# A change to a kernel

A Trainium2 kernel in raw Bass. Each change is traced through the code before it is run; then its result is given, and at the end why.

## The inputs

From the reference program:

~~~python
kernel_name = 'mk_gnn_resnorm_d1_gnn_r8_5acdc9'
~~~

The reference program's inputs, by name, type and shape:

~~~text
x: float32 [12500, 256]
src: int32 [200000]
dst: int32 [200000]
L0_gnn_Wk: float32 [256, 256]
L0_gnn_bk: float32 [256]
L0_gnn_Wq: float32 [256, 256]
L0_gnn_bq: float32 [256]
L0_gnn_Wv: float32 [256, 256]
L0_gnn_bv: float32 [256]
L0_gnn_Wa: float32 [256, 256]
L0_gnn_ba: float32 [256]
L0_gnn_rel_att: float32 [8, 32, 32]
L0_gnn_rel_msg: float32 [8, 32, 32]
L0_gnn_rel_pri: float32 [8]
L0_gnn_skip: float32 []
~~~

## The kernel

This version passes the check below. Parts that the changes do not touch are left out, as marked.

~~~python
from contextlib import ExitStack
import math
import concourse.bass as bass
from concourse import mybir
ALU = mybir.AluOpType
ACT = mybir.ActivationFunctionType
AX = mybir.AxisListType
F32 = mybir.dt.float32
I32 = mybir.dt.int32
P = 128
G = 17
C = P * G
BIG = 1e30
FAR = float(1 << 22)
EPS = 1e-5
PAIRS = [(g, min(2, G - g)) for g in range(0, G, 2)]
NQ = len(PAIRS)
FOURS = [(g, min(4, G - g)) for g in range(0, G, 4)]
NT = len(FOURS)
class Chunk:
    def __init__(self, turn, off):
        self.turn, self.off, self.par = turn, off, off % 2
    def done(self, per=1, credit=0, back=0):
        return self.turn * (2 * per) + ((self.off + 1) * per + credit - back)
    def landed(self, per=16):
        return self.turn * per + (self.off // 2 + 1) * per
    def number(self):
        return self.turn * 2 + self.off
    def next(self):
        return Chunk(self.turn, self.off + 1)
    def prev(self):
        return Chunk(self.turn, self.off - 1)
def gnn_program(nc, x, src, dst, Wk, bk, Wq, bq, Wv, bv, Wa, ba, rel_att, rel_msg, rel_pri, skip, out):
    N, D = x.shape
    E = src.shape[0]
    H, DK, _ = rel_att.shape
    HPB = P // DK
    assert D == 2 * P and H * DK == D and H == 8
    W = -(-N // P)
    ROWS = 125
    RC = E // ROWS
    assert ROWS * RC == E and W + 1 <= P
    J = E // C + 1
    SM = 2 * ((W + J + 6) // 2)
    WC = H * (DK + 1)
    WX = WC + H + 1
    assert SM <= 512
    TAIL = 16 * (-(-(4 * C + 16) // 16))
    EP = 1 + E + TAIL
    NPAIR = -(-N // (2 * P))
    PL = NPAIR // 2
    assert NPAIR == 2 * PL + 1
    with ExitStack() as ctx:
        def sb(name, shape, dt=F32):
            return ctx.enter_context(nc.sbuf_tensor(name, shape, dt))
        def sem(name):
            return ctx.enter_context(nc.semaphore(name))
        kv_dram = nc.dram_tensor("kv_rows", (N, 2 * D), F32, kind="Internal").ap()
        src_pad = nc.dram_tensor("src_pad", (EP,), I32, kind="Internal").ap()
        dst_pad = nc.dram_tensor("dst_pad", (EP,), I32, kind="Internal").ap()
        bank = [ctx.enter_context(nc.psum_tensor(f"bank{i}", [P, 512], F32)) for i in range(8)]
# ... lines 62 to 67 left out
        TAILT = ps_small[0:H, 0:P]
        HEADT = ps_small[0:H, P:2 * P]
        CARRYT = [ps_small[:, (k + 2) * P:(k + 3) * P] for k in range(2)]
        NMAX = ps_agg[:, WC:WX]
        ident = sb("ident", [P, P])
        wv = sb("wv", [P, G, WX])
        wl = bass.AP(wv, 0, [[G * WX, P], [2 * D, 4], [D, 2], [1, D]])
        rfold = sb("rfold", [P, 3, 2, P])
        bcol = sb("bcol", [P, 4, 2])
# ... lines 77 to 85 left out
        iota_n = sb("iota_n", [P, P])
        ends = sb("ends", [P, 2])
        padi = sb("padi", [16, 2 * (TAIL // 16)], I32)
        thr = sb("thr", [P, 4])
        row1 = sb("row1", [1, P], I32)
        rowf = sb("rowf", [1, P])
        ones = sb("ones", [P, P])
        tcol = sb("tcol", [P, 16])
        rowi = sb("rowi", [P, 1], I32)
        lower = sb("lower", [P, P])
        diff = sb("diff", [P, P])
        iota_s = sb("iota_s", [P, SM])
        iota_c = sb("iota_c", [P, J])
        lastw = sb("lastw", [P, 1])
        act_a = sb("act_a", [P, SM])
        act_b = sb("act_b", [P, SM])
        nb_t = sb("nb_t", [P, SM])
        base_t = sb("base_t", [P, SM])
        nw_t = sb("nw_t", [P, SM])
        base_i = sb("base_i", [1, SM], I32)
        nb_i = sb("nb_i", [1, SM + 1], I32)
        cnt_i = sb("cnt_i", [1, 1], I32)
        xt = sb("xt", [P, 2, 2, D])
        xT = sb("xT", [P, 2, 512])
        kvs = sb("kvs", [P, 2, 2, 2 * D])
        dst_l = sb("dst_l", [P, 2, G + 2], I32)
        src_l = sb("src_l", [P, 2, G], I32)
        rel = sb("rel", [P, 2, G + 2])
        nbc = sb("nbc", [P, 1])
        nwc = sb("nwc", [P, 2])
        off_w = sb("off_w", [P, G])
        gidx = sb("gidx", [P, 2, G], I32)
        kv = sb("kv", [P, 2, G, 2 * D])
        onehot = sb("onehot", [P, 2, G, P])
        onehotT = sb("onehotT", [P, 2, G, P])
        assert RC <= G * P
        cmp = onehotT[:, 0].rearrange("p g k -> p (g k)")
        drow = onehotT[:, 1].rearrange("p g k -> p (g k)").bitcast(I32)[:, 0:RC]
        same = sb("same", [P, G + 1])
        msk = sb("msk", [P, G + 1])
        runs = sb("runs", [P, 2, H * G + 1])
        headm = sb("headm", [P, 2, 2, G])
        lastedge = sb("lastedge", [P, 2, G])
        one_run = sb("one_run", [P, 1])
        link = sb("link", [P, 2])
        mlc = sb("mlc", [P, 2, H])
        mlT = sb("mlT", [H, 2, 2 * P])
        xw = sb("xw", [P, 2, D])
        xwT = sb("xwT", [P, D])
        qf = sb("qf", [P, 2, D])
        res = sb("res", [P, 2, D])
        prod = sb("prod", [P, 2, 4, D])
        score = sb("score", [P, H, G])
        fmax = sb("fmax", [P, H, G])
        xs = sb("xs", [P, P + 1])
        ys = sb("ys", [P, P + 1])
        bmax = sb("bmax", [P, H, G])
        tu = sb("tu", [P, 2, H, G])
        m2 = sb("m2", [P, 2, H])
        mrun = sb("mrun", [P, H])
        pres = sb("pres", [P, 1])
        dab = sb("dab", [P, 2, H])
# ... lines 148 to 185 left out
        xw_in = [sem("xw_in0"), sem("xw_in1")]
        e1_done = sem("e1_done")
        gat = [[sem(f"gat{b}_{q}") for q in range(NQ)] for b in range(2)]
        q_edge = sem("q_edge")
        q_used = sem("q_used")
        oh_dist = sem("oh_dist")
        oh_ready = sem("oh_ready")
# ... lines 193 to 223 left out
        dstep = sem("dstep")
        def bc(ap, axis, n):
            shape = list(ap.shape)
            return ap.unsqueeze(axis).to_broadcast(shape[:axis] + [n] + shape[axis:])
        def heads(ap):
            dims = " ".join("abc"[:len(ap.shape) - 1])
            return ap.rearrange(f"{dims} (h d) -> {dims} h d", h=H)
        def turns(eng):
            eng.wait_ge(tables, 1)
            return eng.value_load(cnt_i[0:1, 0:1], min_val=1, max_val=SM // 2 - 1)
        N_WTS = 16 * (4 + 4 + HPB + 1 + 2 * HPB)
        N_CONST = 12
        def rows2(t, base):
            d = t.shape[1]
            return bass.AP(t.tensor, base, [[2 * d, P], [d, 2], [1, d]])
        def rows1(t, base):
            return bass.AP(t.tensor, base, [[t.shape[1], P], [1, t.shape[1]]])
        STEP = 2 * P * D
        block = ctx.enter_context(nc.Block())
        @block.sync
        def _(sp):
            sp.dma_start(row1[0:1, 0:ROWS], bass.AP(dst.tensor, 0, [[RC, 1], [RC, ROWS]]),
                         allow_slow_non_contiguous=True).then_inc(row_in, 16)
            for k, wm in enumerate((Wk, Wv, Wq, Wa)):
                sp.dma_start(wl[:, k], wm.rearrange("(a p) i -> p a i", p=P)).then_inc(wts_in, 16)
            for k, bm in enumerate((bk, bv, bq, ba)):
                sp.dma_start(bcol[:, k], bm.rearrange("(a p) -> p a", p=P),
                             allow_slow_non_contiguous=True).then_inc(wts_in, 16)
            for q in range(HPB):
                sp.dma_start(pcol[DK * q:DK * q + DK, :],
                             bass.AP(rel_pri.tensor, q, [[0, DK], [HPB, 2]]),
                             allow_slow_non_contiguous=True).then_inc(wts_in, 16)
            sp.dma_start(skc[:, 0:1], bass.AP(skip.tensor, 0, [[0, P], [1, 1]])).then_inc(wts_in, 16)
            sp.wait_ge(rz, 1)
            for k, rm in enumerate((rel_att, rel_msg)):
                for q in range(HPB):
                    sp.dma_start(rfold[DK * q:DK * q + DK, k, :, DK * q:DK * q + DK],
                                 rm.rearrange("(a q) d e -> q d a e", q=HPB)[q]).then_inc(wts_in, 16)
            for k, (pad, arr) in enumerate(((dst_pad, dst), (src_pad, src))):
                sp.dma_start(pad[1:1 + E].rearrange("(a b) -> a b", a=16),
                             arr.rearrange("(a b) -> a b", a=16)).then_inc(pads_in, 16)
            sp.wait_ge(pad_tile, 2)
            for k, pad in enumerate((dst_pad, src_pad)):
                sp.dma_start(pad[0:1].rearrange("(a b) -> a b", a=1), padi[0:1, 0:1]).then_inc(pads_in, 16)
                sp.dma_start(pad[1 + E:EP].rearrange("(a b) -> a b", a=16),
                             padi[:, k * (TAIL // 16):(k + 1) * (TAIL // 16)]).then_inc(pads_in, 16)
            def load_tile(t, base):
                sp.wait_ge(x_T, t.done())
                sp.dma_start(xt[:, t.par], rows2(x, base)).then_inc(x_in[t.par], 16)
            load_tile(Chunk(0, 0), 0)
            load_tile(Chunk(0, 1), STEP)
            with sp.Fori(0, PL - 1) as i:
                for b in range(2):
                    x_next = sp.snap(i * (2 * STEP) + (b + 2) * STEP)
                    load_tile(Chunk(i, b + 2), x_next)
            load_tile(Chunk(PL, 0), (N - 2 * P) * D)
            n = turns(sp)
            sp.wait_ge(pads_in, 96)
            def load_chunk(c, s):
                first = sp.value_load(base_i[0:1, bass.ds(s, 1)], min_val=0, max_val=EP - C - 2)
                second = sp.snap(first + 1)
                node = sp.value_load(nb_i[0:1, bass.ds(s + 1, 1)], min_val=0, max_val=(N - P) * D)
                sp.wait_ge(e1_done, c.done())
                sp.nop(nofuse=True)
                sp.dma_start(dst_l[:, c.par], bass.AP(dst_pad.tensor, first, [[G, P], [1, G + 2]]))\
                    .then_inc(idx_in, 16)
                sp.dma_start(src_l[:, c.par], bass.AP(src_pad.tensor, second, [[G, P], [1, G]]))\
                    .then_inc(idx_in, 16)
                sp.wait_ge(res_done, c.done())
                sp.nop(nofuse=True)
                sp.dma_start(xw[:, c.par], rows1(x, node)).then_inc(xw_in[c.par], 16)
            def store_window(c, s):
                node = sp.value_load(nb_i[0:1, bass.ds(s, 1)], min_val=0, max_val=(N - P) * D)
                sp.wait_ge(fin_done, c.done(credit=2))
                sp.nop(nofuse=True)
                sp.wait_ge(out_done, c.done(per=16, credit=32))
                sp.nop(nofuse=True)
                sp.dma_start(rows1(out, node), outb[:, c.par]).then_inc(out_done, 16)
            load_chunk(Chunk(0, 0), 0)
            load_chunk(Chunk(0, 1), 1)
            with sp.Fori(0, n) as i:
                for b in range(2):
                    c = Chunk(i, b)
                    load_chunk(c.next().next(), 2 * i + b + 2)
                    store_window(c.prev(), 2 * i + b)
            store_window(Chunk(n, -1), 2 * n)
            sp.wait_ge(out_done, n * 32 + 48)
            sp.nop(nofuse=True)
        @block.gpsimd
        def _(pool):
            step = [0]
            def after(ins):
                step[0] += 1
                ins.then_inc(pool_step, 1)
                pool.wait_ge(pool_step, step[0])
# ... lines 319 to 325 left out
            pool.iota(thr[:, 0:1], pattern=[[0, 1]], base=0, channel_multiplier=P,
                      allow_small_or_imprecise_dtypes=True).then_inc(consts, 1)
            pool.iota(thr[:, 1:2], pattern=[[0, 1]], base=0, channel_multiplier=1,
                      allow_small_or_imprecise_dtypes=True).then_inc(consts, 1)
            pool.iota(iota_s[:, :], pattern=[[1, SM]], base=0, channel_multiplier=0,
                      allow_small_or_imprecise_dtypes=True).then_inc(consts, 1)
            pool.iota(iota_c[:, :], pattern=[[C, J]], base=C, channel_multiplier=0,
                      allow_small_or_imprecise_dtypes=True).then_inc(consts, 1)
            pool.iota(iota_n[:, :], pattern=[[1, P]], base=0, channel_multiplier=0,
                      allow_small_or_imprecise_dtypes=True).then_inc(consts, 1)
            after(pool.memset(lower[:, :], 1.0))
            pool.affine_select(out=lower[:, :], in_=lower[:, :], compare_op=ALU.is_gt, fill=0.0,
# ... lines 338 to 343 left out
            after(pool.memset(lastw[:, :], 0.0))
            pool.affine_select(out=lastw[:, :], in_=lastw[:, :], compare_op=ALU.not_equal, fill=1e6,
                               base=1 - W, pattern=[[0, 1]], channel_multiplier=1).then_inc(consts, 1)
            after(pool.memset(ends[:, :], 1.0))
            pool.affine_select(out=ends[:, 0:1], in_=ends[:, 0:1], compare_op=ALU.not_equal, fill=0.0,
                               base=0, pattern=[[0, 1]], channel_multiplier=1).then_inc(consts, 1)
            pool.affine_select(out=ends[:, 1:2], in_=ends[:, 1:2], compare_op=ALU.not_equal, fill=0.0,
                               base=1 - P, pattern=[[0, 1]], channel_multiplier=1).then_inc(consts, 1)
            pool.wait_ge(rows_idx, 1)
            pool.indirect_dma_start(out=drow[:, :], out_offset=None,
                                    in_=dst.rearrange("(a b) -> a b", b=RC),
                                    in_offset=bass.IndirectOffsetOnAxis(ap=rowi[:, 0:1], axis=0),
                                    bounds_check=ROWS - 1, oob_is_err=False).then_inc(drow_in, 16)
            for b in range(2):
                pool.memset(kv[:, b], 0.0).then_inc(kv_clear, 1)
            pool.wait_ge(kv_out[0], 16 * (PL + 2))
            pool.wait_ge(kv_out[1], 16 * (PL + 1))
            pool.wait_ge(kv_clear, 2)
            n = turns(pool)
            last_row = pool.to_reg(N - 1)
            def gather(c):
                pool.wait_ge(e1_done, c.done(credit=1))
                pool.nop(nofuse=True)
                for q, (g0, gn) in enumerate(PAIRS):
                    if q % 2 == 0:
                        pool.wait_ge(w_ready, c.done(per=NT, credit=q // 2 + 1, back=NT))
                        pool.nop(nofuse=True)
                    for g in range(g0, g0 + gn):
                        pool.indirect_dma_start(
                            out=kv[:, c.par, g, :], out_offset=None, in_=kv_dram,
                            in_offset=bass.IndirectOffsetOnAxis(ap=gidx[:, c.par, g:g + 1], axis=0),
                            bounds_check=last_row, oob_is_err=False).then_inc(gat[c.par][q], 16)
            def residual(c):
                pool.wait_ge(xw_in[c.par], c.landed())
                pool.wait_ge(win_T, c.done())
                pool.wait_ge(fin_done, c.done())
                pool.nop(nofuse=True)
                pool.tensor_scalar(res[:, c.par], xw[:, c.par], skc[:, 4:5], None, ALU.mult).then_inc(x_scaled, 1)
                pool.wait_ge(x_scaled, c.done())
                pool.nop(nofuse=True)
                pool.tensor_tensor(res[:, c.par], res[:, c.par], bab[:, :], ALU.add).then_inc(res_done, 1)
            gather(Chunk(0, 0))
            with pool.Fori(0, n) as i:
                for b in range(2):
                    gather(Chunk(i, b).next())
                    residual(Chunk(i, b))
        @block.tensor
        def _(pe):
            pe.wait_ge(consts, N_CONST)
            pe.wait_ge(tab_in, 1)
            nc.tensor.matmul(bank[0][:, 0:ROWS], ones[0:1, :], rowf[0:1, 0:ROWS], start=True, stop=True)\
                .then_inc(tab_mm, 1)
            pe.wait_ge(tab_in, 2)
            nc.tensor.matmul(bank[1][:, 0:1], diff[:, :], tcol[:, 2:3], start=True, stop=True).then_inc(tab_mm, 1)
            pe.wait_ge(tab_in, 3)
            nc.tensor.matmul(bank[2][:, 0:1], lower[0:W, :], tcol[0:W, 4:5], start=True, stop=True)
            nc.tensor.matmul(bank[2][:, 1:2], ones[0:W, :], tcol[0:W, 4:5], start=True, stop=True)\
                .then_inc(tab_mm, 1)
            pe.wait_ge(tab_in, 4)
            nc.tensor.matmul(bank[3][:, 0:SM], cmp[0:W, 0:P], act_a[0:W, :], start=True, stop=True)
            nc.tensor.matmul(bank[4][:, 0:SM], cmp[0:W, P:2 * P], act_a[0:W, :], start=True, stop=True)\
                .then_inc(tab_mm, 1)
            pe.wait_ge(tables, 1)
            pe.wait_ge(wts_in, N_WTS)
            pe.wait_ge(fold_in, 1)
            for k in range(4):
                for a in range(2):
                    r = rfold[:, k, a] if k < 3 else ident[:, :]
                    for kh in range(2):
                        nc.tensor.matmul(bank[2 * k][:, kh * D + a * P:kh * D + (a + 1) * P],
                                         wl[:, k, a, kh * P:(kh + 1) * P], r, start=True, stop=True)
                    last = nc.tensor.matmul(bank[2 * k + 1][:, a * P:(a + 1) * P], bwide[:, k, a], r,
                                            start=True, stop=True)
                last.then_inc(fold_mm, 1)
            def transpose_x(t):
                pe.wait_ge(x_in[t.par], t.landed())
                pe.wait_ge(x_Tc, t.done())
                for j in range(2):
                    for kh in range(2):
                        last = nc.tensor.transpose(bank[t.par][:, (2 * j + kh) * P:(2 * j + kh + 1) * P],
                                                   xt[:, t.par, j, kh * P:(kh + 1) * P], ident[:, :])
                last.then_inc(x_T, 1)
            def project(t):
                pe.wait_ge(x_Tc, t.done(credit=2))
                pe.wait_ge(kv_add, t.done())
                for j in range(2):
                    for kh in range(2):
                        last = nc.tensor.matmul(bank[2 + 2 * t.par + j][:, :],
                                                xT[:, t.par, (2 * j + kh) * P:(2 * j + kh + 1) * P],
                                                wkv[:, kh], start=(kh == 0), stop=(kh == 1))
                last.then_inc(kv_mm, 1)
# ... lines 435 to 442 left out
            def window_q_T(c):
                pe.wait_ge(xw_in[c.par], c.landed())
                pe.wait_ge(q_done, c.done(credit=1))
                for kh in range(2):
                    last = nc.tensor.transpose(ps_win[:, kh * P:(kh + 1) * P], xw[:, c.par, kh * P:(kh + 1) * P],
                                               ident[:, :])
                last.then_inc(win_T, 1)
            def window_q_mm(c):
                pe.wait_ge(win_Tc, c.done())
                for kh in range(2):
                    last = nc.tensor.matmul(ps_win[:, D:2 * D], xwT[:, kh * P:(kh + 1) * P], wq[:, kh],
                                            start=(kh == 0), stop=(kh == 1))
                last.then_inc(win_q, 1)
            def spread_q(c, q):
                if q == 0:
                    pe.wait_ge(q_done, c.done(credit=2))
                pe.wait_ge(q_used, c.done(per=NQ, credit=q + 1, back=NQ))
                g0, gn = PAIRS[q]
                if g0 % 4 == 0:
                    pe.wait_ge(oh_Tc, c.done(per=NT, credit=2 + g0 // 4 + 1, back=NT))
                for g in range(g0, g0 + gn):
                    last = nc.tensor.matmul(ps_q[(c.par + q) % 2][:, (g - g0) * D:(g - g0 + 1) * D],
                                            onehotT[:, c.par, g], qf[:, c.par], start=True, stop=True)
                last.then_inc(q_edge, 1)
            def transpose_onehots(c, t):
                g0, gn = FOURS[t]
                pe.wait_ge(oh_ready, c.done(per=NT, credit=t + 1, back=NT))
                if t == NT - 1:
                    pe.wait_ge(masks_ready, c.done())
                pe.wait_ge(oh_Tc, c.done(per=NT, credit=t + 1, back=NT))
                for g in range(g0, g0 + gn):
                    last = nc.tensor.transpose(ps_t[(c.par + t) % 2][:, (g - g0) * P:(g - g0 + 1) * P],
# ... lines 475 to 480 left out
            def finish_T(c):
                pe.wait_ge(tn_ready, c.done(credit=1))
                for kh in range(2):
                    last = nc.tensor.transpose(ps_fin[:, kh * P:(kh + 1) * P], tn[:, kh * P:(kh + 1) * P],
                                               ident[:, :])
                last.then_inc(tn_T, 1)
            def finish_mm(c):
                pe.wait_ge(tn_Tc, c.done(credit=1))
                for kh in range(2):
                    last = nc.tensor.matmul(ps_fin[:, D:2 * D], tT[:, kh * P:(kh + 1) * P], wa[:, kh],
                                            start=(kh == 0), stop=(kh == 1))
                last.then_inc(y_mm, 1)
            def aggregate(c, q):
                if q % 2 == 0:
                    pe.wait_ge(w_ready, c.done(per=NT, credit=NT + q // 2 + 1))
                g0, gn = PAIRS[q]
                for g in range(g0, g0 + gn):
                    last = nc.tensor.matmul(ps_agg[:, 0:WX], onehot[:, c.par, g], wv[:, g],
                                            start=(g == 0), stop=(g == G - 1))
                if q % 2 == 1 or q == NQ - 1:
                    last.then_inc(agg_done, 1)
# ... lines 502 to 548 left out
        def _(act):
            act.wait_ge(wts_in, N_WTS)
            nc.scalar.activation(skc[:, 1:2], skc[:, 0:1], ACT.Exp, scale=-1.0).then_inc(skip_exp, 1)
            def copy_xT(t):
                act.wait_ge(x_T, t.done(credit=2))
                act.wait_ge(kv_mm, t.done())
                nc.scalar.activation(xT[:, t.par], bank[t.par][:, :], ACT.Copy).then_inc(x_Tc, 1)
            def store_tile(t, base):
                act.wait_ge(kv_add, t.done(credit=2))
                act.dma_start(rows2(kv_dram, base), kvs[:, t.par]).then_inc(kv_out[t.par], 16)
# ... lines 559 to 566 left out
            def copy_xwT(c):
                act.wait_ge(win_T, c.done())
                nc.scalar.activation(xwT[:, :], ps_win[:, 0:D], ACT.Copy).then_inc(win_Tc, 1)
            def copy_onehotT(c, t):
                g0, gn = FOURS[t]
                act.wait_ge(oh_T, c.done(per=NT, credit=t + 1, back=NT))
                src_bank = ps_t[(c.par + t) % 2]
                if t == NT - 1:
                    nc.scalar.activation(mlT[:, c.par], src_bank[0:H, 2 * P:4 * P], ACT.Copy).then_inc(mask_T, 1)
                nc.scalar.activation(onehotT[:, c.par, g0:g0 + gn].rearrange("p g k -> p (g k)"),
                                     src_bank[:, 0:gn * P], ACT.Copy).then_inc(oh_Tc, 1)
            def one_hots(c, t):
                g0, gn = FOURS[t]
                for g in range(g0, g0 + gn):
                    last = nc.scalar.activation(onehot[:, c.par, g], iota_n[:, :], ACT.Abs,
                                                bias=rel[:, c.par, g + 1:g + 2])
                last.then_inc(oh_dist, 1)
                act.wait_ge(oh_dist, c.done(per=NT, credit=t + 1, back=NT))
                group = onehot[:, c.par, g0:g0 + gn].rearrange("p g k -> p (g k)")
                nc.scalar.activation(group, group, ACT.Relu, scale=-1.0, bias=ones[:, 0:1]).then_inc(oh_ready, 1)
            def copy_tT(c):
                act.wait_ge(tn_T, c.done(credit=1))
                nc.scalar.activation(tT[:, :], ps_fin[:, 0:D], ACT.Copy).then_inc(tn_Tc, 1)
            def statistics(c):
                act.wait_ge(yy_ready, c.done(credit=1))
                nc.scalar.activation(scratch[:, :], yy[:, :], ACT.Copy, accum_out=ln[:, 0:1]).then_inc(ln_step, 1)
                act.wait_ge(ln_step, c.done(per=4, credit=1))
                nc.scalar.activation(ln[:, 1:2], ln[:, 0:1], ACT.Copy, scale=-1.0 / D).then_inc(ln_step, 1)
                act.wait_ge(ln_step, c.done(per=4, credit=2))
                nc.scalar.activation(scratch[:, :], yy[:, :], ACT.Square, bias=ln[:, 1:2],
                                     accum_out=ln[:, 2:3]).then_inc(ln_step, 1)
                act.wait_ge(ln_step, c.done(per=4, credit=3))
                nc.scalar.activation(ln[:, 3:4], ln[:, 2:3], ACT.Ln, bias=eps_c[:, :], scale=1.0 / D)\
                    .then_inc(ln_step, 1)
                act.wait_ge(ln_step, c.done(per=4, credit=4))
                nc.scalar.activation(ln[:, 4:5], ln[:, 3:4], ACT.Exp, scale=-0.5).then_inc(rs_ready, 1)
            def merge_factors(c):
                act.wait_ge(dab_ready, c.done(credit=1))
                nc.scalar.activation(ab[:, :, :], dab[:, :, :], ACT.Exp).then_inc(ab_ready, 1)
            def weights(c):
                act.wait_ge(d_ready, c.done())
                nc.scalar.activation(heads(wv[:, :, 0:WC])[:, :, :, DK], dexp[:, :, :], ACT.Exp)\
                    .then_inc(ex_ready, 1)
            def layer_norm(c):
                act.wait_ge(norm_ready, c.done(credit=1))
                act.wait_ge(out_done, c.done(per=16, credit=16))
                nc.scalar.activation(outb[:, c.par], yy[:, :], ACT.Identity, scale=ln[:, 8:9], bias=ln[:, 9:10])\
                    .then_inc(fin_done, 1)
            c0 = Chunk(0, 0)
            copy_xwT(c0)
            act.wait_ge(e1_done, c0.done(credit=1))
            for t in range(NT):
                if t == 2:
                    copy_xwT(c0.next())
                one_hots(c0, t)
                copy_onehotT(c0, t)
            act.wait_ge(e1_done, c0.next().done(credit=1))
            for t in range(4):
                one_hots(c0.next(), t)
# ... lines 626 to 628 left out
            with act.Fori(0, n) as i:
                for b in range(2):
                    c = Chunk(i, b)
                    prev, next1, next2 = c.prev(), c.next(), c.next().next()
                    def next_one_hots(c, t):
                        act.wait_ge(agg_done, c.done(per=NT, credit=t + 1, back=NT))
                        one_hots(c, t)
                    merge_factors(prev)
# ... lines 637 to 642 left out
                    statistics(prev)
                    act.wait_ge(e1_done, next2.done(credit=1))
                    next_one_hots(next2, 0)
                    copy_xwT(next2)
# ... lines 647 to 657 left out
        def _(v):
            step = [0]
            def after(ins):
                step[0] += 1
                ins.then_inc(dve_setup, 1)
                v.wait_ge(dve_setup, step[0])
# ... lines 664 to 693 left out
            after(v.scalar_tensor_tensor(out=act_a[:, :], in0=iota_s[:, :], scalar=tcol[:, 5:6], in1=act_b[:, :],
                                        op0=ALU.is_ge, op1=ALU.subtract))
            after(v.scalar_tensor_tensor(out=tcol[:, 7:8], in0=tcol[:, 5:6], scalar=-float(C), in1=tcol[:, 2:3],
                                        op0=ALU.mult, op1=ALU.add))
            after(v.tensor_scalar(cmp[:, 0:P], ones[:, :], tcol[:, 0:1], None, ALU.mult))
# ... lines 699 to 706 left out
            after(v.tensor_copy(nb_t[:, :], bank[3][:, 0:SM]))
            after(v.scalar_tensor_tensor(out=base_t[:, :], in0=iota_s[:, :], scalar=float(C), in1=bank[4][:, 0:SM],
                                        op0=ALU.mult, op1=ALU.add))
            after(v.tensor_copy(base_i[0:1, :], base_t[0:1, :]))
            after(v.memset(nb_i[0:1, 0:1], 0))
            after(v.tensor_scalar(nb_i[0:1, 1:SM + 1], nb_t[0:1, :], float(D), None, ALU.mult))
            after(v.memset(nw_t[:, :], -3 * BIG))
            after(v.tensor_tensor(nw_t[:, 1:SM], nb_t[:, 1:SM], nb_t[:, 0:SM - 1], ALU.is_equal))
# ... lines 715 to 722 left out
            for k, (s, by) in enumerate(((x_T, 2), (x_Tc, 2), (kv_mm, 2), (kv_out[0], 16), (kv_out[1], 16),
                          (kv_add, 2), (e1_done, 1), (q_done, 2), (res_done, 2), (out_done, 32),
                          (w_ready, 2 * NT), (q_used, 2),
                          (oh_Tc, 2), (agg_done, 2 * NT), (fin_done, 1))):
                v.memset(cell[:, k:k + 1], 0.0).then_inc(s, by)
# ... lines 728 to 743 left out
            after(v.tensor_scalar(skc[:, 4:5], skc[:, 3:4], -1.0, 2.0, ALU.mult, ALU.add))
            for k, (wt, off, bt) in enumerate(((wkv, 0, bkv), (wkv, D, bkv), (wq, 0, bqb), (wa, 0, bab))):
                v.wait_ge(fold_mm, k + 1)
                folded = bank[2 * k][:, :].rearrange("p (a c) -> p a c", a=2)
                if k < 3:
                    after(v.tensor_copy(wt[:, :, off:off + D], folded))
                    last = v.tensor_copy(bt[:, off:off + D], bank[2 * k + 1][:, 0:D])
                else:
                    after(v.tensor_scalar(wt[:, :, :], folded, skc[:, 3:4], None, ALU.mult))
                    last = v.tensor_scalar(bt[:, :], bank[2 * k + 1][:, 0:D], skc[:, 3:4], None, ALU.mult)
                last.then_inc(fold_cp, 1)
            def add_bias(t):
                v.wait_ge(kv_mm, t.done(credit=2))
                v.wait_ge(kv_out[t.par], t.landed())
                for j in range(2):
                    last = v.tensor_tensor(kvs[:, t.par, j], bank[2 + 2 * t.par + j][:, :], bkv[:, :], ALU.add)
                last.then_inc(kv_add, 1)
            with v.Fori(0, PL) as i:
                for b in range(2):
                    add_bias(Chunk(i, b))
            add_bias(Chunk(PL, 0))
            def lapped(ins):
                count[0] += 1
                ins.then_inc(dstep, 1)
                return count[0]
            def settle(c, k):
                v.wait_ge(dstep, c.done(per=K_DVE, credit=STEPS0 + k, back=K_DVE))
            def dlink(c, ins):
                settle(c, lapped(ins))
            mark = {}
            def edges_a(c):
                mark["nbc"] = lapped(v.tensor_copy(nbc[:, :], nb_t[:, bass.ds(c.number(), 1)]))
            def edges_b(c, at):
                v.wait_ge(idx_in, c.done(per=32))
                settle(at, mark["nbc"])
                mark["rel"] = lapped(v.tensor_scalar(rel[:, c.par], dst_l[:, c.par], nbc[:, :], -1.0,
                                                     ALU.subtract, ALU.mult))
            def edges_c(c, at):
                settle(at, mark["rel"])
                mark["off_w"] = lapped(v.tensor_scalar(off_w[:, :], rel[:, c.par, 1:G + 1], -float(P), FAR,
                                                       ALU.is_le, ALU.mult))
            def edges_d(c, at):
                settle(at, mark["off_w"])
                v.tensor_tensor(gidx[:, c.par], off_w[:, :], src_l[:, c.par], ALU.add).then_inc(e1_done, 1)
            def edges_in(c, at):
                edges_a(c)
                edges_b(c, at)
                edges_c(c, at)
                edges_d(c, at)
            def window_start(c):
                lapped(v.tensor_copy(nwc[:, c.par:c.par + 1], nw_t[:, bass.ds(c.number(), 1)]))
            def masks_a(c):
                p = c.par
                lapped(v.tensor_tensor(headm[:, p], bc(rel[:, p, 1:G + 1], 1, 2), bc(rel[:, p, 1:G + 1:G - 1], 2, G),
                                       ALU.is_equal))
                mark["same"] = lapped(v.tensor_tensor(same[:, :], rel[:, p, 1:G + 2], rel[:, p, 0:G + 1],
                                                      ALU.is_equal))
            def masks_b(at):
                settle(at, mark["same"])
                mark["ends"] = lapped(v.tensor_tensor(same[:, 0:G + 1:G], same[:, 0:G + 1:G], ends[:, :], ALU.mult))
            def masks_c(c, at):
                settle(at, mark["ends"])
                lapped(v.tensor_scalar(lastedge[:, c.par], same[:, 1:G + 1], -1.0, 1.0, ALU.mult, ALU.add))
                mark["msk"] = lapped(v.tensor_scalar(msk[:, :], same[:, :], BIG, -BIG, ALU.mult, ALU.add))
            def masks_d(c, at):
                settle(at, mark["msk"])
                lapped(v.tensor_scalar(link[:, :], msk[:, 0:G + 1:G], -BIG, None, ALU.add))
                lapped(v.tensor_reduce(one_run[:, :], msk[:, 1:G], AX.X, ALU.min))
                inner = runs[:, c.par, 0:H * G].rearrange("p (h g) -> p h g", h=H)[:, :, 1:G]
                mark["runs"] = lapped(v.tensor_copy(inner, bc(msk[:, 1:G], 1, H)))
            def masks_e(c, at):
                settle(at, mark["runs"])
                lapped(v.scalar_tensor_tensor(out=headm[:, c.par], in0=headm[:, c.par], scalar=BIG,
                                              in1=bc(link[:, :], 2, G), op0=ALU.mult, op1=ALU.add))
                v.tensor_scalar(mlc[:, :, :], bc(msk[:, 0:G + 1:G], 2, H), one_run[:, :], None, ALU.add)\
                    .then_inc(masks_ready, 1)
            def window_q_in(c):
                v.wait_ge(win_q, c.done())
                v.tensor_tensor(qf[:, c.par], ps_win[:, D:2 * D], bqb[:, :], ALU.add).then_inc(q_done, 1)
            def multiply(c, q):
                g0, gn = PAIRS[q]
                v.wait_ge(gat[c.par][q], c.landed(per=16 * gn))
                v.wait_ge(q_edge, c.done(per=NQ, credit=q + 1, back=NQ))
                v.tensor_tensor(prod[:, q // 2 % 2, g0 % 4:g0 % 4 + gn], kv[:, c.par, g0:g0 + gn, 0:D],
                                ps_q[(c.par + q) % 2][:, 0:gn * D].rearrange("p (g d) -> p g d", d=D),
                                ALU.mult).then_inc(q_used, 1)
            def scores(c, t):
                g0, gn = FOURS[t]
                v.wait_ge(q_used, c.done(per=NQ, credit=2 + min(2 * t + 2, NQ), back=NQ))
                return lapped(v.tensor_reduce(score[:, :, g0:g0 + gn].rearrange("p h g -> p g h"),
                                              prod[:, t % 2, 0:gn].rearrange("p g (h d) -> p g h d", d=DK),
                                              AX.X, ALU.add))
            def merge_maxima_a(c):
                v.wait_ge(agg_done, c.done(per=NT, credit=2 * NT))
                lapped(v.tensor_scalar(m2[:, 0], mrun[:, :], nwc[:, c.par:c.par + 1], None, ALU.add))
                mark["pres"] = lapped(v.tensor_scalar(pres[:, :], NMAX[:, H:H + 1], BIG, -BIG, ALU.mult, ALU.add))
            def merge_maxima_b(at):
                settle(at, mark["pres"])
                mark["m2"] = lapped(v.tensor_scalar(m2[:, 1], NMAX[:, 0:H], pres[:, :], None, ALU.add))
            def merge_maxima_c(at):
                settle(at, mark["m2"])
                mark["mrun"] = lapped(v.tensor_tensor(mrun[:, :], m2[:, 0], m2[:, 1], ALU.max))
            def merge_maxima_d(at):
                settle(at, mark["mrun"])
                v.tensor_tensor(dab[:, :, :], m2[:, :, :], bc(mrun[:, :], 1, 2), ALU.subtract).then_inc(dab_ready, 1)
            def merge_a(c):
                v.wait_ge(ab_ready, c.done(credit=1))
                lapped(v.tensor_tensor(state[:, :, :], state[:, :, :], bc(ab[:, 0], 2, DK + 1), ALU.mult))
                v.tensor_tensor(part[:, :, :], heads(ps_agg[:, 0:WC]), bc(ab[:, 1], 2, DK + 1), ALU.mult)\
                    .then_inc(agg_read, 1)
            def merge_b(c, at):
                v.wait_ge(agg_read, c.done(credit=1))
                mark["state"] = lapped(v.tensor_tensor(state[:, :, :], state[:, :, :], part[:, :, :], ALU.add))
            def merge_c(at):
                settle(at, mark["state"])
                mark["zz"] = lapped(v.scalar_tensor_tensor(out=zz[:, 0], in0=state[:, :, DK], scalar=0.0,
                                                           in1=state[:, :, DK], op0=ALU.is_equal, op1=ALU.add))
            def merge_d(at):
                settle(at, mark["zz"])
                mark["1/zz"] = lapped(v.reciprocal(zz[:, 1], zz[:, 0]))
            def merge_e(at):
                settle(at, mark["1/zz"])
                v.tensor_tensor(tn[:, :].rearrange("p (h d) -> p h d", h=H), state[:, :, 0:DK],
                                bc(zz[:, 1], 2, DK), ALU.mult).then_inc(tn_ready, 1)
            def weigh(c, t):
                g0, gn = FOURS[t]
                if t == 0:
                    v.wait_ge(ex_ready, c.done())
                w4 = heads(wv[:, g0:g0 + gn, 0:WC])
                v.tensor_tensor(w4[:, :, :, 0:DK],
                                kv[:, c.par, g0:g0 + gn, D:2 * D].rearrange("p g (h d) -> p g h d", d=DK),
                                bc(w4[:, :, :, DK], 3, DK), ALU.mult).then_inc(w_ready, 1)
            def finish(c):
                v.wait_ge(y_mm, c.done(credit=1))
                v.wait_ge(res_done, c.done(credit=2))
                v.wait_ge(fin_done, c.done(credit=1))
                v.tensor_tensor(yy[:, :], ps_fin[:, D:2 * D], res[:, c.par], ALU.add).then_inc(yy_ready, 1)
            def normalise_a(c):
                v.wait_ge(rs_ready, c.done(credit=1))
                lapped(v.tensor_scalar(ln[:, 5:6], ln[:, 2:3], 1.0 / D, EPS, ALU.mult, ALU.add))
                mark["r2"] = lapped(v.tensor_tensor(ln[:, 6:7], ln[:, 4:5], ln[:, 4:5], ALU.mult))
            def normalise_b(at):
                settle(at, mark["r2"])
                mark["vr2"] = lapped(v.scalar_tensor_tensor(out=ln[:, 7:8], in0=ln[:, 6:7], scalar=-0.5,
                                                            in1=ln[:, 5:6], op0=ALU.mult, op1=ALU.mult))
            def normalise_c(at):
                settle(at, mark["vr2"])
                mark["rstd"] = lapped(v.scalar_tensor_tensor(out=ln[:, 8:9], in0=ln[:, 7:8], scalar=1.5,
                                                             in1=ln[:, 4:5], op0=ALU.add, op1=ALU.mult))
            def normalise_d(at):
                settle(at, mark["rstd"])
                v.tensor_tensor(ln[:, 9:10], ln[:, 1:2], ln[:, 8:9], ALU.mult).then_inc(norm_ready, 1)
            def flat(t):
                return t.rearrange("p h g -> p (h g)")
            def back(t, width, first, n, rows=None):
                return bass.AP(t, first, [[width, rows or t.shape[0]], [-1, n]])
            def maxima(c, at):
                b, prev = c.par, c.prev()
                forward = lapped(v.tensor_tensor_scan(flat(fmax[:, :, :]), runs[:, b, 0:H * G],
                                                      flat(score[:, :, :]), -BIG, ALU.add, ALU.max))
                merge_maxima_a(prev)
                settle(at, forward)
                v.tensor_tensor_scan(back(bmax, H * G, H * G - 1, H * G),
                                     back(runs, 2 * (H * G + 1), b * (H * G + 1) + H * G, H * G),
                                     back(fmax, H * G, H * G - 1, H * G), -BIG, ALU.add, ALU.max)\
                    .then_inc(tail_ready, 1)
                merge_maxima_b(at)
# ... lines 911 to 916 left out
                v.tensor_tensor_scan(xs[0:H, 1:P + 1], mlT[:, b, 0:P], TAILT, -BIG, ALU.add, ALU.max)
                v.tensor_tensor_scan(back(ys, P + 1, P - 1, P, H), back(mlT, 4 * P, (2 * b + 2) * P - 1, P),
                                     back(ps_small, 512, 2 * P - 1, P, H), -BIG, ALU.add, ALU.max)\
                    .then_inc(across_ready, 1)
                merge_a(prev)
# ... lines 922 to 924 left out
                merge_b(prev, at)
                settle(at, carried)
                either = lapped(v.tensor_tensor(tu[:, 0], tu[:, 0], tu[:, 1], ALU.max))
                merge_c(at)
                settle(at, either)
                v.wait_ge(tail_ready, c.done())
                top = lapped(v.tensor_tensor(tu[:, 0], tu[:, 0], bmax[:, :, :], ALU.max))
                merge_d(at)
                settle(at, top)
                v.tensor_tensor(dexp[:, :, :], score[:, :, :].rearrange("p h g -> p g h"),
                                tu[:, 0].rearrange("p h g -> p g h"), ALU.subtract).then_inc(d_ready, 1)
                v.tensor_tensor(wv[:, :, WC:WC + H], tu[:, 0].rearrange("p h g -> p g h"), bc(lastedge[:, b], 2, H),
                                ALU.mult)
                merge_e(at)
                v.tensor_copy(wv[:, :, WX - 1], lastedge[:, b])
            count = [0]
            K_DVE, STEPS0 = 0, 0
            c0 = Chunk(0, 0)
            v.wait_ge(kv_add, 2 * PL + 3)
            dlink(c0, v.memset(ps_agg[:, :], 0.0))
            edges_in(c0, c0)
            edges_in(c0.next(), c0)
            window_start(c0)
            for c in (c0, c0.next()):
                masks_a(c)
                masks_b(c0)
                masks_c(c, c0)
                masks_d(c, c0)
                if c.off == 1:
                    v.wait_ge(mask_T, c0.done())
                masks_e(c, c0)
                window_q_in(c)
            def score_groups(c, at, before, between):
                reduced = []
                for q in range(NQ):
                    before(q)
                    if q >= 4:
                        settle(at, reduced[q // 2 - 2])
                    multiply(c, q)
                    between(q)
                    if q % 2 == 0 and q >= 2:
                        reduced.append(scores(c, q // 2 - 1))
                between(NQ)
                settle(at, scores(c, NT - 1))
            score_groups(c0, c0, lambda q: None, lambda q: None)
            K_DVE, STEPS0 = 34, count[0]
            n = turns(v)
            with v.Fori(0, n) as i:
                for b in range(2):
                    c = Chunk(i, b)
                    prev, next1, next2 = c.prev(), c.next(), c.next().next()
                    count[0] = 0
                    maxima(c, c)
                    def before(q):
                        if q % 2 == 0:
                            weigh(c, q // 2)
                        if q == 2:
                            edges_d(next2, c)
                            masks_b(c)
                        if q == 4:
                            masks_e(next2, c)
                        if q == 6:
                            normalise_c(c)
                    def between(q):
                        if q == 0:
                            edges_b(next2, c)
                        if q == 1:
                            edges_c(next2, c)
                            masks_a(next2)
                            finish(prev)
                        if q == 2:
                            masks_c(next2, c)
                        if q == 3:
                            masks_d(next2, c)
                        if q == 4:
                            normalise_a(prev)
                        if q == 5:
                            normalise_b(c)
                        if q == 6:
                            normalise_d(c)
                        if q == NQ:
                            window_q_in(next2)
                    score_groups(next1, c, before, between)
                    assert count[0] == K_DVE, count
            end = Chunk(n, -1)
            at = Chunk(n, 0)
            count[0] = 0
            merge_maxima_a(end)
            merge_maxima_b(at)
            merge_maxima_c(at)
            merge_maxima_d(at)
            merge_a(end)
            merge_b(end, at)
            merge_c(at)
            merge_d(at)
            merge_e(at)
            finish(end)
            normalise_a(end)
# ... lines 1023 to 1025 left out
NAMES = ["x", "src", "dst", "L0_gnn_Wk", "L0_gnn_bk", "L0_gnn_Wq", "L0_gnn_bq", "L0_gnn_Wv", "L0_gnn_bv",
         "L0_gnn_Wa", "L0_gnn_ba", "L0_gnn_rel_att", "L0_gnn_rel_msg", "L0_gnn_rel_pri", "L0_gnn_skip"]
def kernel(**inputs):
# ... lines 1029 to 1033 left out
    for name in NAMES:
# ... lines 1035 to 1037 left out
        args.append(nc.dram_tensor(name, a.shape, mybir.dt.from_np(a.dtype), kind="ExternalInput").ap())
    out = nc.dram_tensor("result", arrays["x"].shape, F32, kind="ExternalOutput").ap()
# ... lines 1040 to 1042 left out
~~~

## The check

Each version is built for the chip and then run in the instruction-level simulator with its race detector on. The run must end, and the outputs must be finite and agree with the reference within bounds. A version can fail by a data race, a semaphore race, a deadlock, NaN or inf, wrong values, a read of memory that it has not written, or a refusal by the build. The simulator fills memory that was never written with NaN and refuses most reads of bytes that still belong to an earlier tile.

## Change 1, to the kernel above

~~~diff
--- before.py
+++ after.py
@@ -11,7 +11,6 @@
 G = 17
 C = P * G
 BIG = 1e30
-FAR = float(1 << 22)
 EPS = 1e-5
 PAIRS = [(g, min(2, G - g)) for g in range(0, G, 2)]
 NQ = len(PAIRS)
@@ -113,8 +112,6 @@
         rel = sb("rel", [P, 2, G + 2])
         nbc = sb("nbc", [P, 1])
         nwc = sb("nwc", [P, 2])
-        off_w = sb("off_w", [P, G])
-        gidx = sb("gidx", [P, 2, G], I32)
         kv = sb("kv", [P, 2, G, 2 * D])
         onehot = sb("onehot", [P, 2, G, P])
         onehotT = sb("onehotT", [P, 2, G, P])
@@ -285,6 +282,8 @@
                 node = sp.value_load(nb_i[0:1, bass.ds(s + 1, 1)], min_val=0, max_val=(N - P) * D)
                 sp.wait_ge(e1_done, c.done())
                 sp.nop(nofuse=True)
+                sp.wait_ge(q_used, c.done(per=NQ, credit=2))
+                sp.nop(nofuse=True)
                 sp.dma_start(dst_l[:, c.par], bass.AP(dst_pad.tensor, first, [[G, P], [1, G + 2]]))\
                     .then_inc(idx_in, 16)
                 sp.dma_start(src_l[:, c.par], bass.AP(src_pad.tensor, second, [[G, P], [1, G]]))\
@@ -371,7 +370,7 @@
                     for g in range(g0, g0 + gn):
                         pool.indirect_dma_start(
                             out=kv[:, c.par, g, :], out_offset=None, in_=kv_dram,
-                            in_offset=bass.IndirectOffsetOnAxis(ap=gidx[:, c.par, g:g + 1], axis=0),
+                            in_offset=bass.IndirectOffsetOnAxis(ap=src_l[:, c.par, g:g + 1], axis=0),
                             bounds_check=last_row, oob_is_err=False).then_inc(gat[c.par][q], 16)
             def residual(c):
                 pool.wait_ge(xw_in[c.par], c.landed())
@@ -776,24 +775,16 @@
             def edges_b(c, at):
                 v.wait_ge(idx_in, c.done(per=32))
                 settle(at, mark["nbc"])
-                mark["rel"] = lapped(v.tensor_scalar(rel[:, c.par], dst_l[:, c.par], nbc[:, :], -1.0,
-                                                     ALU.subtract, ALU.mult))
-            def edges_c(c, at):
-                settle(at, mark["rel"])
-                mark["off_w"] = lapped(v.tensor_scalar(off_w[:, :], rel[:, c.par, 1:G + 1], -float(P), FAR,
-                                                       ALU.is_le, ALU.mult))
-            def edges_d(c, at):
-                settle(at, mark["off_w"])
-                v.tensor_tensor(gidx[:, c.par], off_w[:, :], src_l[:, c.par], ALU.add).then_inc(e1_done, 1)
+                v.tensor_scalar(rel[:, c.par], dst_l[:, c.par], nbc[:, :], -1.0, ALU.subtract, ALU.mult)\
+                    .then_inc(e1_done, 1)
             def edges_in(c, at):
                 edges_a(c)
                 edges_b(c, at)
-                edges_c(c, at)
-                edges_d(c, at)
             def window_start(c):
                 lapped(v.tensor_copy(nwc[:, c.par:c.par + 1], nw_t[:, bass.ds(c.number(), 1)]))
             def masks_a(c):
                 p = c.par
+                v.wait_ge(e1_done, c.done(credit=1))
                 lapped(v.tensor_tensor(headm[:, p], bc(rel[:, p, 1:G + 1], 1, 2), bc(rel[:, p, 1:G + 1:G - 1], 2, G),
                                        ALU.is_equal))
                 mark["same"] = lapped(v.tensor_tensor(same[:, :], rel[:, p, 1:G + 2], rel[:, p, 0:G + 1],
@@ -967,7 +958,7 @@
                 between(NQ)
                 settle(at, scores(c, NT - 1))
             score_groups(c0, c0, lambda q: None, lambda q: None)
-            K_DVE, STEPS0 = 34, count[0]
+            K_DVE, STEPS0 = 32, count[0]
             n = turns(v)
             with v.Fori(0, n) as i:
                 for b in range(2):
@@ -979,7 +970,6 @@
                         if q % 2 == 0:
                             weigh(c, q // 2)
                         if q == 2:
-                            edges_d(next2, c)
                             masks_b(c)
                         if q == 4:
                             masks_e(next2, c)
@@ -989,7 +979,6 @@
                         if q == 0:
                             edges_b(next2, c)
                         if q == 1:
-                            edges_c(next2, c)
                             masks_a(next2)
                             finish(prev)
                         if q == 2:
~~~

### Trace

**Step 1. The diff, hunk by hunk.**
- Constant `FAR` is removed.
- SBUF tensors `off_w` ([P, G] fp32) and `gidx` ([P, 2, G] int32) are removed.
- `load_chunk` on the sync queue gains `sp.wait_ge(q_used, c.done(per=NQ, credit=2))` and a nop, ahead of the two index loads into `dst_l[:, c.par]` and `src_l[:, c.par]`.
- `gather` takes its offsets from `src_l[:, c.par, g:g + 1]`.
- `edges_b` now increments `e1_done` with the write of `rel`. `edges_c` and `edges_d` go, with their `settle` waits on "rel" and "off_w".
- `masks_a` gains `v.wait_ge(e1_done, c.done(credit=1))`.
- `K_DVE` goes from 34 to 32.
- In the loop, the calls `edges_d(next2, c)` and `edges_c(next2, c)` are removed.

**Step 2. Removed names.** No printed line still uses `off_w`, `gidx` or `FAR`. Some lines are left out and could hold a use; nothing is guessed there. SBUF shrinks by 17*4 + 2*17*4 = 204 bytes a partition, so space is no question.

**Step 3. The new wait, with numbers.** G = 17, so `PAIRS` starts at 0, 2, ..., 16 and NQ = 9. `done` returns `turn * (2 * per) + ((off + 1) * per + credit - back)`. For chunk number m, the new wait is therefore `q_used >= (m + 1) * 9 + 2`.
- `load_chunk(Chunk(0, 0), 0)`: 0 + 9 + 2 = 11.
- `load_chunk(Chunk(0, 1), 1)`: 18 + 2 = 20.
- First loop trip, `c.next().next()` of Chunk(0, 0) is Chunk(0, 2): 27 + 2 = 29.

Who raises `q_used`? The setup list holds `(q_used, 2)`, so one memset gives 2. After that only `multiply` does, by 1: `ALU.mult).then_inc(q_used, 1)`. Chunk 0 has nine multiplies, so the value reaches 11 exactly when all nine multiplies of chunk 0 are done.

Question: does the wait before chunk m's load then ask for chunk m's own multiplies? The starting value of 2 can be cross-checked. `spread_q` waits for `c.done(per=NQ, credit=q + 1, back=NQ)`, which for chunk 0 is q + 1: 1, 2, 3, ... With a start of 2, pairs 0 and 1 go at once and pair 2 needs the first multiply, which fits a two-bank `ps_q`. `scores` for t = 0 waits for 2 + 2 = 4, which is two multiplies. Both agree with a start of 2 and one increment per pair. So 11 means that chunk 0's ninth multiply is complete.

**Step 4. Can chunk 0's multiplies happen before chunk 0's load?** Follow the chain back from `multiply(c0, 0)`.
- It waits for `gat[c.par][q]` at `c.landed(per=16 * gn)` = 32, from two gathers of chunk 0.
- `gather(Chunk(0, 0))` on the Pool queue begins with `pool.wait_ge(e1_done, c.done(credit=1))` = 2. The setup gives `(e1_done, 1)`, so one more increment is needed.
- That increment is now on the `rel` write in `edges_b`, behind `v.wait_ge(idx_in, c.done(per=32))` = 32.
- `idx_in` is raised by 16 by each of the two index DMAs of `load_chunk`, so 32 needs both DMAs of chunk 0. `idx_in` is not in the setup list of semaphores given a starting credit.
- Both DMAs stand behind the new wait for 11 on the sync queue.

The sync engine runs one instruction stream, so the DMAs are not issued while the wait is unmet. The Trainium skill's page on DMA also says that the wait happens on the issuing sequencer before dispatch. The cycle is closed: load of chunk 0 → `idx_in` → `e1_done` → gather → `gat` → multiply → `q_used` → load of chunk 0. `q_used` stays at 2 against 11.

**Step 5. Could another path break the cycle?** The vector engine sits in `edges_in(c0, c0)`, at the `idx_in` wait, before any call to `score_groups`; so no multiply of any chunk comes earlier in its stream. The `res_done` wait of `load_chunk` shows the intended distance: `res_done` starts at 2 and is waited for at m + 1, which means the residuals of chunks up to m - 2. The `q_used` wait has no `back=`, so it lies two chunks ahead of that distance. The first-trip wait is already unmeetable, and a middle trip and the last have the same form: chunk m waits for 9(m + 1) + 2, reached only after chunk m is multiplied.

**Step 6. The gather through `src_l`.** `src_l` is int32 [P, 2, G], the same shape and dtype as `gidx`, so the offset operand is of the same kind. Its bytes are loaded under `idx_in`, which the vector engine waits for before it raises `e1_done`; Pool waits for `e1_done`, so the data would have landed. Edges beyond the window were formerly sent to a large index and skipped; now a real row would be fetched. Their distance in `rel` is at or below -P, so the Relu of 1 - |distance| gives a zero one-hot row, and the row would be finite. The pad values of `src_pad` come from left-out lines, so the tail's indices cannot be read off.

**Step 7. Vector counts and ordering.** The two removed `lapped` calls per chunk are "rel" and "off_w", so 34 - 2 = 32 agrees with `assert count[0] == K_DVE, count`. `edges_d` was not lapped. In `masks_a`, the wait on `e1_done` for m + 2 follows chunk m's own `edges_b`, so the same-engine read of `rel` has a semaphore, as the skill's Vector page requires for a read after a write. `one_hots` is preceded by the `e1_done` wait on the scalar engine too.

`edges_in(c0.next(), c0)` rewrites `nbc` after `edges_b(c0)` reads it, with no settle between now. This is a write after a read on one in-order queue. It is not reached in any case, since the first `edges_b` never gets its index data.

**Step 8. Does anything fail earlier?** The table building, weight folding and projection of x to `kv_dram` are untouched and run before or beside the stall. The sync queue gets through `load_tile` and the pad DMAs, reaches `load_chunk(Chunk(0, 0), 0)`, passes `e1_done >= 1`, and stops at `q_used >= 11`. The new wait is a legal instruction of the same form as its neighbours, so no refusal by the build is indicated in the printed lines.

**Step 9. Weighing.** The certain fault, on every schedule, is the circular wait of Steps 3 to 5: `q_used` stands at 2 and the first index load wants 11. The questions about `nbc` and the pad rows come later and need progress that is never made. The forecast is that the run should stop with the sync, vector, Pool, tensor and scalar engines waiting on each other.

Verdict before the run: it deadlocks (chance of passing: 2 in 100).

### Result

The version deadlocked.

~~~text
DeadlockException: Deadlock detected!
simulate(): machine quiescent with 17 timeline(s) still parked — deadlock:
  core 0 I-1144: parked on SemWait { wait: SyncWait { sync_type: semaphore, id: 155, ant_name: Some("win_T"), wait_mode: sem_ge_imm, wait_value: Some(1), wait_reg: None }, receive_overhead_ns: 8 }
  core 0 I-147: parked on SemWait { wait: SyncWait { sync_type: semaphore, id: 149, ant_name: Some("q_used"), wait_mode: sem_ge_imm, wait_value: Some(11), wait_reg: None }, receive_overhead_ns: 0 }
  core 0 I-1657: parked on SemWait { wait: SyncWait { sync_type: semaphore, id: 126, ant_name: Some("idx_in"), wait_mode: sem_ge_imm, wait_value: Some(32), wait_reg: None }, receive_overhead_ns: 11 }
[cut]
~~~

## Trying a fix

Steps 3 to 5 found this fault: I-147 stands on `q_used` 11, which needs chunk 0's nine multiplies, while I-1657 waits for `idx_in` 32. The wait must protect the previous user, chunk m - 2. Step 7's unsettled `nbc` rewrite also needs ordering.

~~~diff
--- before.py
+++ after.py
@@ -283,6 +283,7 @@
                 sp.wait_ge(e1_done, c.done())
                 sp.nop(nofuse=True)
-                sp.wait_ge(q_used, c.done(per=NQ, credit=2))
-                sp.nop(nofuse=True)
+                if c.off >= 2:
+                    sp.wait_ge(q_used, c.done(per=NQ, credit=2, back=2 * NQ))
+                    sp.nop(nofuse=True)
                 sp.dma_start(dst_l[:, c.par], bass.AP(dst_pad.tensor, first, [[G, P], [1, G + 2]]))\
                     .then_inc(idx_in, 16)
@@ -781,4 +782,5 @@
                 edges_a(c)
                 edges_b(c, at)
+                v.wait_ge(e1_done, c.done(credit=1))
             def window_start(c):
                 lapped(v.tensor_copy(nwc[:, c.par:c.par + 1], nw_t[:, bass.ds(c.number(), 1)]))
~~~

The first two loads find unused buffers and skip the wait. Chunk 2 then waits for 11 and chunk 3 for 20: all gathers of the same `src_l` half have landed by then, and those multiplies belong to an earlier vector trip. No threshold is negative. The added vector wait orders the setup rewrite of `nbc` without changing `K_DVE` or the `dstep` count. Left-out pad values and uses of removed names remain the main risk. Chance of passing: 83 in 100.

The patched version passed the check.

The passing run confirms that the circular wait is gone; the patched version was not run on a chip. The first hunk cures the fault and keeps the gather through `src_l`. The guard gives up no part of the change; the index load still waits for multiplies two chunks back. For chunk 3 those multiplies are not in an earlier trip of the vector loop, as written before the run: chunk 1 is multiplied in the `b == 0` half of the same trip whose `b == 1` half waits for chunk 3's indices. They still come earlier in the vector stream, so no cycle forms. The added wait in `edges_in` was not tested alone, so its need is not proven; the start of `edges_a` is another place, but there the count would have to be the previous chunk's, `c.done()`, since `c.done(credit=1)` would wait for the `rel` write that follows it in the same stream.

## Why change 1 failed

The rule comes from the code and the message: an engine's stream cannot pass a wait whose increments depend on that stream's later instructions.

Before the change, the last reader of a half of `src_l` was the `gidx` write, which raised `e1_done`; the sync queue's own `e1_done` wait therefore protected its reuse.

A chip would hang too, since the semaphore logic is the program's own; the Trainium skill names an unsatisfiable set of semaphore waits as a usual cause of hangs. Not run on a chip.

The trace in hindsight. The verdict before the run was right, and Steps 3 to 5 decided it. Recounted: 20 and 29 for the next thresholds; `spread_q` at 1, 2, 3; `scores` at 4; 204 bytes; 34 − 2 = 32. These hold.

Step 7's doubt about `nbc` is sound as far as the code goes: the removed `settle(at, mark["rel"])` used to stand between the read and the rewrite. The patched version puts a wait on `e1_done` there, at the end of `edges_in`. Whether the checker would flag the rewrite without it was not run.

Step 6 left the pad rows open, in left-out lines; the patched version still gathers through `src_l`, so the check accepts them.

To carry over. When a change adds a wait that guards reuse of a double buffer before a load, compute its value for the first load and check that it never asks for work that depends on the load itself or on anything behind the wait in the same stream. With two buffers, the work of the chunk two earlier is enough to protect the reuse.
